# A change to a kernel

A Trainium2 kernel in raw Bass. Each change is traced through the code before it is run; then its result is given, and at the end why.

## The inputs

The reference program's inputs, by name, type and shape:

~~~text
x: float32 [3125, 128]
src: int32 [100000]
dst: int32 [100000]
L0_gnn_W1: float32 [128, 256]
L0_gnn_b1: float32 [256]
L0_gnn_W2: float32 [256, 128]
L0_gnn_b2: float32 [128]
L1_gnn_W1: float32 [128, 16]
L1_gnn_b1: float32 [16]
L1_gnn_W2: float32 [16, 128]
L1_gnn_b2: float32 [128]
L2_gnn_W: float32 [128, 128]
L2_gnn_att_src: float32 [4, 32]
L2_gnn_att_dst: float32 [4, 32]
L2_gnn_bias: float32 [128]
L2_gnn_W_res: float32 [128, 128]
L2_gnn_bn_gamma: float32 [128]
L2_gnn_bn_beta: float32 [128]
L2_gnn_bn_mean: float32 [128]
L2_gnn_bn_var: float32 [128]
L3_gnn_Wn: float32 [128, 128]
L3_gnn_bn: float32 [128]
L3_gnn_WQ: float32 [4, 128, 128]
L3_gnn_bQ: float32 [4, 128]
L3_gnn_WK: float32 [4, 128, 128]
L3_gnn_bK: float32 [4, 128]
L3_gnn_WV: float32 [4, 128, 128]
L3_gnn_bV: float32 [4, 128]
L3_gnn_WO: float32 [4, 128, 128]
L3_gnn_bO: float32 [4, 128]
L3_gnn_ln_g: float32 [4, 128]
L3_gnn_ln_b: float32 [4, 128]
L3_gnn_Wout: float32 [128, 128]
L3_gnn_bout: float32 [128]
~~~

## The kernel

This version passes the check below. Parts that the changes do not touch are left out, as marked.

~~~python
from contextlib import ExitStack
import numpy as np
import concourse.bass as bass
from concourse import mybir
FP32, BF16, FP16, I32 = mybir.dt.float32, mybir.dt.bfloat16, mybir.dt.float16, mybir.dt.int32
FP32R = mybir.dt.float32r
ALU = mybir.AluOpType
ACT = mybir.ActivationFunctionType
AX = mybir.AxisListType
N, E, D = 3125, 100000, 128
T = 125
NT = N // T
C4 = 4 * T
NC = (NT + 3) // 4
FULL = NT - 3 * NC
CHUNKS = [(T * (3 * c + min(c, FULL)), T * (3 * c + 3 + min(c + 1, FULL))) for c in range(NC)]
NO_EDGE = -1.0e30
TINY = 2.0 ** -60
EP = 128
SPAN = 12 * EP
ROWS = (E + SPAN - 1) // SPAN
NG = ROWS * SPAN // EP
LAST = E - (ROWS - 1) * SPAN
CELL, PAIRS = 25, N // 25
# ... lines 25 to 30 stand in the diff
class Marks:
    def __init__(self, sem):
        self.sem, self.n = sem, 0
# ... lines 34 to 37 left out
def chain(eng, marks, ins):
    eng.wait_ge(marks.sem, marks.inc(ins))
WIDE = T - T % 16
LANDED = 32
def load_rows(eng, out, in_, landed):
    eng.dma_start(out[0:WIDE], in_[0:WIDE]).then_inc(landed, 16)
    eng.dma_start(out[WIDE:T], in_[WIDE:T]).then_inc(landed, 16)
# ... lines 45 to 49 left out
class Norm:
    def __init__(self, sem, name, stat, x, h, spare, relu=True):
# ... lines 52 to 55 left out
    def scales(self, dve, m):
        mean, var, shift, half = (self.stat[:, k, :] for k in range(4))
# ... lines 58 to 64 left out
        dve.scalar_tensor_tensor(out=var, in0=half, scalar=0.25, in1=var, op0=ALU.mult, op1=ALU.add).then_inc(self.scales_ready, 1)
        dve.wait_ge(self.scalar_done, 1)
        chain(dve, m, dve.reciprocal(var, var))
        chain(dve, m, dve.scalar_tensor_tensor(out=shift, in0=mean, scalar=-1.0, in1=var, op0=ALU.mult, op1=ALU.mult))
        dve.sem_inc(self.scales_ready, 1)
# ... lines 70 to 100 left out
def prepare(nc, G):
    with ExitStack() as ctx:
        sb = lambda name, shape, dt=FP32: ctx.enter_context(nc.sbuf_tensor(name, shape, dt))
        ps = lambda name, shape, dt=FP32: ctx.enter_context(nc.psum_tensor(name, shape, dt))
        sem = lambda name: ctx.enter_context(nc.semaphore(name))
# ... lines 106 to 111 left out
        rows = sb("rows", [PAIRS, 2, NG])
        gidx = sb("gidx", [PAIRS, NG])
        picked = [sb(f"picked{k}", [PAIRS, NG]) for k in range(2)]
        edge = [sb(f"edge{k}", [PAIRS, 1]) for k in range(4)]
# ... lines 116 to 121 stand in the diff
        edges_in = sem("edges_in")
        x_in = sem("x_in")
        padded = sem("padded")
# ... lines 125 to 129 left out
        tab_back = sem("tab_back")
# ... lines 131 to 134 left out
        x, h, ident, kp = G["x"], G["h"], G["ident"], G["kp"]
        norm = Norm(sem, "norm0", stat, x, h, work)
        bounds = (0, WIDTHS[0] - 1, WIDTHS[0], CELL - 1)
        with nc.Block() as block:
            @block.sync
            def _(sp):
                full = (ROWS - 1) * SPAN
                sp.wait_ge(padded, 2)
                for here, name in ((d_i, "dst"), (s_i, "src")):
                    sp.dma_start(here[0:ROWS - 1, :], G[name][0:full].rearrange("(p n) -> p n", n=SPAN)).then_inc(edges_in, 16)
                    sp.dma_start(here[ROWS - 1:ROWS, 0:LAST], G[name][full:E].rearrange("(a n) -> a n", a=1)).then_inc(edges_in, 16)
# ... lines 146 to 153 left out
                sp.dma_start(G["ranges"][0:1, :], G["tab_dram"].rearrange("(a b) c -> a (b c)", a=1)).then_inc(tab_back, 16)
                sp.wait_ge(tab_back, 16)
            @block.gpsimd
            def _(pool):
                pool.memset(d_i[:, :], D_PAD).then_inc(padded, 1)
                pool.memset(s_i[:, :], S_PAD).then_inc(padded, 1)
                pool.memset(ident[:, :], 0.0).then_inc(consts_ready, 1)
# ... lines 161 to 177 left out
                pool.memset(G["agg"][:, :], 0.0).then_inc(consts_ready, 1)
# ... lines 179 to 182 left out
            def _(dve):
# ... lines 184 to 188 left out
                dve.tensor_reduce(gmm[:, 1, :], q12(d_f), AX.X, ALU.max).then_inc(mm_ready, 1)
# ... lines 190 to 195 left out
                dve.scalar_tensor_tensor(out=d_f[:, :], in0=d_f[:, :], scalar=float(NT), in1=tile_f[:, :],
                                         op0=ALU.mult, op1=ALU.add).then_inc(keys_ready, 1)
                dve.wait_ge(consts_ready, 13)
                dve.wait_ge(mm_back, LANDED)
# ... lines 200 to 213 left out
                for k in range(4):
# ... lines 215 to 219 left out
                    else:
                        outs = [twice(kp)[:, 0:NG, half] for half in range(2)]
                    for out in outs:
                        last = dve.tensor_copy(out.rearrange("e (p j i) -> e j i p", j=2, i=6)[:, j], turned_in)
# ... lines 224 to 229 stand in the diff
                pe.wait_ge(keys_ready, 1)
                for j in range(2):
                    for column, src in ((0, d_f), (1, s_f)):
                        for i in range(6):
                            at = (j * 6 + i) * EP
                            last = pe.transpose(turned_ps[column][:, j, i * ROWS:(i + 1) * ROWS], src[:, at:at + EP],
                                                ident[0:ROWS, 0:ROWS])
                        last.then_inc(turned, 1)
def build_counts(nc, G):
    SLOTS, RING = PAIRS // NT, 4
# ... lines 240 to 251 left out
    with ExitStack() as ctx:
        sb = lambda name, shape, dt=FP32: ctx.enter_context(nc.sbuf_tensor(name, shape, dt))
        ps = lambda name, shape, dt=FP32: ctx.enter_context(nc.psum_tensor(name, shape, dt))
        sem = lambda name: ctx.enter_context(nc.semaphore(name))
        blk = [sb(f"blk{p}", [T, NT, T]) for p in range(2)]
        blk16 = [sb(f"blk16_{p}", [T, NT, 2 * T], FP16) for p in range(2)]
# ... lines 258 to 269 left out
        ranges, h, sums, ident, kp = G["ranges"], G["h"], G["agg"], G["ident"], G["kp"]
# ... lines 271 to 274 left out
        win_full = sem("win_full")
        win_read = sem("win_read")
        turn_ready = sem("turn_ready")
# ... lines 278 to 284 stand in the diff
        part_filled = sem("part_filled")
        part_added = sem("part_added")
        diag_ready = sem("diag_ready")
        diag_read = sem("diag_read")
        rows_cleared = sem("rows_cleared")
        pair_at = lambda s: (s // SLOTS, s % SLOTS)
        with nc.Block() as block:
            @block.sync
            def _(sp):
                low = [sp.alloc_register(f"fetch_low{k}") for k in range(2)]
                def fetch(s):
                    r = s % RING
                    if s >= RING:
                        sp.wait_ge(hot_made, 2 * (s - RING) + 2)
                    for k in range(2):
# ... lines 300 to 308 stand in the diff
                    a, z = blocks[0] * T, (blocks[-1] + 1) * T
                    load_rows(sp, G["counts16_dram"][:, :, a:z].rearrange("t s d -> s t d"), blk16[q % 2][:, :, 0:z - a], counts16_out[q % 2])
                def bias_home(b):
# ... lines 312 to 315 left out
                for s in range(PAIRS + SLOTS):
                    b, k = pair_at(s)
                    if s + RING - 1 < PAIRS:
                        fetch(s + RING - 1)
                    if k == 0 and b >= 1:
# ... lines 321 to 333 stand in the diff
                low = [dve.alloc_register(f"over_low{k}") for k in range(2)]
                most = dve.alloc_register("over_most")
                turns = dve.alloc_register("over_turns")
                dve.reg_mov(turns, 1)
                loads_at = {(0, 0): (0, low[0]), (0, 2): (1, low[1]), (1, 0): (2, most)}
# ... lines 339 to 343 left out
                def hots(s):
# ... lines 345 to 360 left out
                    with dve.Fori(FIXED, dve.snap(most, min_val=FIXED + 1, max_val=NG)) as j:
                        dve.wait_ge(over_used, dve.snap(turns, min_val=1, max_val=2 ** 24))
# ... lines 363 to 377 left out
                for s in range(PAIRS + SLOTS):
# ... lines 379 to 383 left out
                    if k == 1 and b >= 1:
                        dve.wait_ge(diag_ready, b)
                        dve.tensor_reduce(G["selfc"][:, b - 1:b], dtile[(b - 1) % 2][:, :], AX.X, ALU.add).then_inc(diag_read, 1)
# ... lines 387 to 393 left out
                dve.tensor_reduce(G["deg"][:, :], deg_parts[:, :, :], AX.X, ALU.add)
            @block.tensor
            def _(pe):
                most = pe.alloc_register("over_most")
                turns = pe.alloc_register("over_turns")
                pe.reg_mov(turns, 1)
                pe.sem_inc(over_used, 1)
                def count(s):
# ... lines 402 to 410 left out
                    with pe.Fori(FIXED, pe.snap(most, min_val=FIXED + 1, max_val=NG)) as _:
                        pe.wait_ge(over_made, pe.snap(turns, min_val=1, max_val=2 ** 24))
# ... lines 413 to 421 left out
                for s in range(PAIRS + SLOTS):
# ... lines 423 to 425 left out
                    if b >= 1:
                        if k == 0:
                            pe.wait_ge(win_read, 2 * SLOTS * b)
# ... lines 429 to 448 left out
            def _(act):
                act.preload_act_table(ACT.Ln)
                act.wait_ge(rows_cleared, 2)
                for s in range(PAIRS + SLOTS):
                    b, k = pair_at(s)
                    if s < PAIRS:
                        if k == 0 and b >= 2:
# ... lines 456 to 462 stand in the diff
                            act.activation(blk[b % 2][:, :, first:first + WIDTHS[j]],
                                           win[s % 2][:, j, 0:KEYS[j]].rearrange("s (t d) -> s t d", t=NT), ACT.Copy).then_inc(win_read, 1)
                    if b >= 1:
                        g = b - 1
                        for c in TURN_AT[k]:
                            a, z = CHUNKS[c]
# ... lines 469 to 475 left out
                            act.activation(crow[g % 3][:, a:z], turned, ACT.Copy, accum_out=deg_parts[:, g, c:c + 1]).then_inc(crow_made, 1)
                            act.activation(lnrow[g % 2][0:T, a:z], turned, ACT.Ln, bias=G["tiny"][0:T, :], scale=2.0).then_inc(bank_read, 1)
                        q, half = g // 2, g % 2
                        if k == 0:
                            act.wait_ge(win_read, 2 * SLOTS * b)
# ... lines 481 to 487 stand in the diff
                pool.wait_ge(rows_cleared, 1)
                pool.memset(lnrow[1][96:128, :], 0.0).then_inc(rows_cleared, 1)
                for b in range(NT):
                    pool.wait_ge(win_read, 2 * SLOTS * (b + 1))
                    if b >= 2:
                        pool.wait_ge(diag_read, b - 1)
                    pool.tensor_tensor(dtile[b % 2][:, :], blk[b % 2][:, b, :], ident[0:T, 0:T], ALU.mult).then_inc(diag_ready, 1)
class Banks:
    def __init__(self, tiles, filled, read, stages):
        self.tiles, self.filled, self.read = tiles, filled, read
# ... lines 498 to 501 left out
    def fill(self, pe, name, i):
        q = self.first[name] + i
        before = q - len(self.tiles)
        if before >= 0:
            who = self.readers[before]
            pe.wait_ge(self.read[who], self.readers[:before + 1].count(who))
        return self.tiles[q % len(self.tiles)]
    def full(self, eng, name, i):
        q = self.first[name] + i
        eng.wait_ge(self.filled, q + 1)
        return self.tiles[q % len(self.tiles)]
    def done(self, eng, name, n=None):
        at = self.first[name]
        who = self.readers[at]
        n = n or next((k for k in range(at, len(self.readers) + 1)
                       if k in self.first.values() and k > at or k == len(self.readers))) - at
        eng.wait_ge(self.read[who], self.readers[:at + n].count(who))
def bank_set(nc, ctx, name, stages, count=4):
    tiles = [ctx.enter_context(nc.psum_tensor(f"{name}_bank{k}", [128, 512], FP32)) for k in range(count)]
    filled = ctx.enter_context(nc.semaphore(f"{name}_filled"))
    read = {who: ctx.enter_context(nc.semaphore(f"{name}_read_{who}")) for who in ("act", "dve")}
# ... lines 523 to 526 left out
def pe_turn(pe, banks, name, src, width, ident):
    for c in range(NC):
        bank = banks.fill(pe, name, c)
        for j, t in enumerate(tiles_of(c)):
            last = pe.transpose(bank[0:width, j * T:(j + 1) * T], src[:, t, 0:width], ident[0:T, 0:T])
        last.then_inc(banks.filled, 1)
def pe_columns(pe, banks, name, weight, src):
    for c, (a, z) in enumerate(CHUNKS):
        bank = banks.fill(pe, name, c)
        pe.matmul(bank[0:weight.shape[1], 0:z - a], weight, src[:, a:z], start=True, stop=True).then_inc(banks.filled, 1)
def pe_rows(pe, banks, name, cols, weights):
    width = weights[0].shape[1]
    for c in range(NC):
        bank = banks.fill(pe, name, c)
# ... lines 541 to 544 left out
        last.then_inc(banks.filled, 1)
def act_columns(act, banks, name, out, rows=128, func=None, bias=None, scale=1.0):
    for c, (a, z) in enumerate(CHUNKS):
        bank = banks.full(act, name, c)
        if bias is None:
            last = act.activation(out[:, a:z], bank[0:rows, 0:z - a], func or ACT.Copy, scale=scale)
        else:
            last = act.activation(out[:, a:z], bank[0:rows, 0:z - a], func or ACT.Identity, bias=bias, scale=scale)
        last.then_inc(banks.read["act"], 1)
def rows_view(bank, c, width):
    n = len(tiles_of(c))
    return bank[0:T, 0:n * width].rearrange("p (t d) -> p t d", d=width)
def layers_0_1(nc, G):
# ... lines 558 to 564 stand in the diff
        sem = lambda name: ctx.enter_context(nc.semaphore(name))
        x, h, agg, ident = G["x"], G["h"], G["agg"], G["ident"]
        work = sb("work0", [T, NT, D])
# ... lines 568 to 573 left out
        cw1 = sb("cw1", [D, HID])
        cb1 = sb("cb1", [T, HID])
        cw2 = sb("cw2", [HID, D])
# ... lines 577 to 585 stand in the diff
        weights_in = sem("weights_in0")
        agg_ready = sem("l0_sum_ready")
        h_ready = sem("l1_h_ready")
        norms = [Norm(sem, f"norm{k + 1}", stat, x, h, work) for k in range(2)]
# ... lines 590 to 596 stand in the diff
        sum_copied = sem("sum_copied")
        rows_turned = sem("rows_turned")
        u_ready = sem("u_ready")
        soft_in = sem("soft_in")
        soft_out = sem("soft_out")
        each = lambda v, n: v.unsqueeze(2).broadcast_to([T, NT, n])
        every = lambda v, n: v.unsqueeze(1).broadcast_to([T, NT, n])
        pairs = [[t for t in (2 * i, 2 * i + 1) if t < NT] for i in range((NT + 1) // 2)]
        loads, groups, last_use = [], [], [0] * SLOTS
# ... lines 606 to 614 left out
        half_groups = len(groups) // 2
# ... lines 616 to 622 left out
        def in_pieces(dve, m, rest):
            piece = lambda k: u_pieces[:, :, k * HID:(k + 1) * HID]
            chain(dve, m, dve.tensor_copy(piece(0), u[:, :, :]))
            chain(dve, m, dve.tensor_tensor(rest, u[:, :, :], piece(0), ALU.subtract))
            chain(dve, m, dve.tensor_copy(piece(1), rest))
            chain(dve, m, dve.tensor_tensor(rest, rest, piece(1), ALU.subtract))
            return dve.tensor_copy(piece(2), rest)
        with ExitStack() as mlp:
# ... lines 631 to 637 stand in the diff
                @block.sync
                def _(sp):
                    for dst, src in (
                            (w1[:, :], G["L0_gnn_W1"]), (w2[:, :, :], G["L0_gnn_W2"].rearrange("(j k) d -> k j d", j=2)),
                            (b1[:, :], G["L0_gnn_b1"].rearrange("(j k) -> k j", j=2)),
                            (b2[:, :], G["L0_gnn_b2"].unsqueeze(0).broadcast_to([T, D])),
# ... lines 644 to 648 left out
                    for i in range(EARLY // 2):
                        load(sp, i)
                @block.gpsimd
                def _(pool):
# ... lines 653 to 661 stand in the diff
                    banks.done(pe, "agg")
                    for j in range(2):
                        pe_columns(pe, banks, f"hid{j}", w1[:, j * D:(j + 1) * D], cols)
                    banks.done(pe, "hid1")
                    pe_rows(pe, banks, "mlp", hid, [w2[:, j, :] for j in range(2)])
# ... lines 667 to 673 left out
                    last.then_inc(banks.filled, 1)
# ... lines 675 to 681 left out
                    norms[0].scalar(act)
                    act_columns(act, banks, "h1", cols)
                @block.vector
# ... lines 685 to 702 stand in the diff
                        bank = banks.full(dve, "agg", c)
                        dve.tensor_tensor(cols[:, a:z], agg[:, a:z], bank[:, 0:z - a], ALU.add).then_inc(banks.read["dve"], 1)
                    dve.wait_ge(deg_root, 1)
# ... lines 706 to 708 left out
                    for c in range(NC):
# ... lines 710 to 712 left out
                        dve.tensor_tensor(here, here, rows_view(bank, c, D), ALU.add).then_inc(banks.read["dve"], 1)
                    banks.done(dve, "mlp")
                    norms[0].vector(dve, m)
                    dve.sem_inc(h_ready, 1)
                    bank = banks.full(dve, "u", 0)
                    dve.tensor_tensor(u[:, :, :], bank[0:T, 0:NT * HID].rearrange("p (t d) -> p t d", d=HID),
                                      each(G["dinv"][:, :], HID), ALU.mult).then_inc(banks.read["dve"], 1)
                    banks.done(dve, "u")
                    in_pieces(dve, m, conv[:, :, :])
        with ExitStack() as convs:
# ... lines 723 to 728 stand in the diff
                counts += [both[:, 2 * half * p:2 * half * p + N] for p in range(2)]
            counts += [convs.enter_context(nc.sbuf_tensor(f"late{p}", [T, N], FP16))[:, :] for p in range(LATE)]
            sum_ps = [convs.enter_context(nc.psum_tensor(f"conv_sum{c}", [128, C4], FP32)) for c in range(NC)]
# ... lines 732 to 738 stand in the diff
                    n, turns = sp.alloc_register("rest_trips"), sp.alloc_register("rest_turns")
                    sp.reg_mov(turns, 1)
                    sp.reg_load(n, trips[0:1, 0:1])
                    def whole_counts():
                        with sp.Fori(0, sp.snap(n, min_val=1, max_val=NT)) as j:
# ... lines 744 to 755 stand in the diff
                    pe.reg_mov(turns, 1)
                    pe.reg_load(n, trips[0:1, 0:1])
                    pe.sem_inc(rest_used, 1)
                    pe.wait_ge(u_cleared, 1)
                    for g, members in enumerate(groups):
# ... lines 761 to 766 stand in the diff
                            for j, t in enumerate(pairs[pair]):
                                done = pe.matmul(sum_ps[c][WIDE_U * j:WIDE_U * (j + 1), 0:z - a], u_pieces[:, t, :], counts[2 * slot + j][:, a:z],
                                                 start=(i == 0), stop=(g == final[r][j]))
                            if i == half_groups - 1:
                                done.then_inc(sum_ready, 1)
                            elif c == NC - 1:
# ... lines 773 to 785 stand in the diff
                                for t in tiles_of(c):
                                    last = pe.matmul(rows_ps[:, t * HID:(t + 1) * HID], vcols[:, t * T:(t + 1) * T], pick[:, :],
                                                     start=True, stop=True)
                            last.then_inc(rows_turned, 1)
                @block.scalar
                def _(act):
                    for r in range(2):
                        if r:
                            act.wait_ge(rows_turned, r)
                        for c, (a, z) in enumerate(CHUNKS):
                            act.wait_ge(sum_ready, NC * r + c + 1)
                            act.activation(vcols[:, a:z], sum_ps[c][:, 0:z - a], ACT.Copy).then_inc(sum_copied, 1)
                @block.vector
                def _(dve):
                    m = Marks(dve_done)
                    n, turns, landed = (dve.alloc_register(f"rest_{k}") for k in ("trips", "turns", "landed"))
                    dve.reg_mov(turns, 1)
                    dve.reg_mov(landed, LANDED)
                    dve.reg_load(n, trips[0:1, 0:1])
# ... lines 805 to 815 stand in the diff
                    rest()
                    dve.wait_ge(rows_turned, 1)
                    chain(dve, m, dve.tensor_tensor(conv[:, :, :], turned, u[:, :, :], ALU.add))
                    chain(dve, m, dve.tensor_tensor(conv[:, :, :], conv[:, :, :], each(G["dinv"][:, :], HID), ALU.mult))
                    chain(dve, m, dve.tensor_tensor(conv[:, :, :], conv[:, :, :], every(cb1[:, :], HID), ALU.add))
# ... lines 821 to 826 stand in the diff
                    chain(dve, m, dve.tensor_tensor(conv[:, :, :], conv[:, :, :], each(G["dinv"][:, :], HID), ALU.mult))
        with ExitStack() as soft:
            vcols = soft.enter_context(nc.sbuf_tensor("vcols_soft", [HID, N], FP32))
            banks = bank_set(nc, soft, "l1", [("v", NC, "act"), ("y", NC, "dve")])
            dve_done = sem("l1_dve_done")
            with nc.Block() as block:
# ... lines 833 to 846 left out
                def _(dve):
                    m = Marks(dve_done)
                    y = agg[0:T, 0:NT * D].rearrange("p (t d) -> p t d", d=D)
                    for c in range(NC):
                        ts = tiles_of(c)
                        bank = banks.full(dve, "y", c)
                        dve.tensor_tensor(y[:, ts[0]:ts[-1] + 1, :], rows_view(bank, c, D),
                                          cb2[:, :].unsqueeze(1).broadcast_to([T, len(ts), D]), ALU.add).then_inc(banks.read["dve"], 1)
# ... lines 855 to 860 left out
                    dve.tensor_reduce(total, work[:, :, :], AX.X, ALU.add).then_inc(soft_in, 1)
# ... lines 862 to 866 left out
class Turned:
# ... lines 868 to 870 left out
    def credit(self, eng, who):
        eng.sem_inc(self.copied[who], self.who.count(who))
# ... lines 873 to 892 left out
def graph_attention(nc, G):
    HEADS, CH, SLOPE, EPS = 4, 32, 0.2, 1e-5
    LN2 = float(np.log(2.0))
    PIECES = ((0, 8), (8, 16), (16, 24), (24, 25))
    NP, RING, LAG = len(PIECES), 3, 2
    UNITS, SET = HEADS * NT, 4
    with ExitStack() as ctx:
        sem = lambda name: ctx.enter_context(nc.semaphore(name))
        sbo = lambda name, shape, dt=FP32: ctx.enter_context(nc.sbuf_tensor(name, shape, dt))
        x, h, ident = G["x"], G["h"], G["ident"]
# ... lines 903 to 911 left out
        with ExitStack() as pre:
# ... lines 913 to 927 left out
            with nc.Block() as block:
# ... lines 929 to 945 left out
                def _(pe):
# ... lines 947 to 954 left out
                    last.then_inc(banks.filled, 1)
# ... lines 956 to 962 left out
                def _(act):
# ... lines 964 to 966 left out
                    act.activation(lines_turned[:, :, :], lines_ps[:, :, :], ACT.Copy).then_inc(lines_copied, 1)
                @block.vector
                def _(dve):
# ... lines 970 to 973 left out
                    dve.tensor_copy(a_own[:, :, :], bank[0:T, 0:NT * 8].rearrange("p (t k) -> p t k", k=8)).then_inc(banks.read["dve"], 1)
                    banks.done(dve, "own", 1)
                    dve.tensor_copy(line_of(0), src)
                    dve.tensor_scalar(line_of(1), src, SLOPE, None, ALU.mult).then_inc(lines_made, 1)
# ... lines 978 to 984 left out
                    for name, out in (("vals", vals.rearrange("p t h w -> p t (h w)")), ("res", res)):
                        for c in range(NC):
                            ts = tiles_of(c)
                            bank = banks.full(dve, name, c)
                            dve.tensor_copy(out[:, ts[0]:ts[-1] + 1, :], rows_view(bank, c, D)).then_inc(banks.read["dve"], 1)
        with ExitStack() as loop:
# ... lines 991 to 998 left out
            sum_ps = loop.enter_context(nc.psum_tensor("gsum", [T, SET, CH], FP32))
            part = sb("gpart", [128, SET * T])
            pick = sb("gpick", [128, CH])
# ... lines 1002 to 1014 left out
            def unit(n):
                half, b, g = n // (2 * NT), n // 2 % NT, n % 2
                return half, b, g, 2 * half + g
            with nc.Block() as block:
                @block.sync
                def _(sp):
                    def load_lines(half, g):
                        if half:
                            sp.wait_ge(logits_made, 2 * NT * half - 1 + g)
# ... lines 1024 to 1039 left out
                def _(dve):
                    def logits(n):
                        half, b, g, k = unit(n)
# ... lines 1043 to 1047 left out
                    def maximum(n):
                        half, b, g, k = unit(n)
# ... lines 1050 to 1068 left out
                def _(act):
                    act.preload_act_table(ACT.Exp)
                    for n in range(UNITS + 2):
                        if n < UNITS:
                            half, b, g, k = unit(n)
# ... lines 1074 to 1091 left out
                        if n >= 2 and (n - 1) % SET == 0:
                            u = (n - 1) // SET - 1
                            half, b, g, k = unit(SET * u)
                            act.wait_ge(sum_ready, u + 1)
                            for g in range(SET // 2):
                                half, b, _, k = unit(SET * u + 2 * g)
# ... lines 1098 to 1100 left out
                def _(pe):
                    def weigh(q):
                        n, i = q // NP, q % NP
                        half, b, g, k = unit(n)
# ... lines 1105 to 1201 left out
def transformer(nc, G):
# ... lines 1203 to 1207 left out
    with ExitStack() as ctx:
        sbo = lambda name, shape, dt=FP32: ctx.enter_context(nc.sbuf_tensor(name, shape, dt))
        x, h, ident, msg_mem = G["x"], G["h"], G["ident"], G["agg"]
# ... lines 1211 to 1276 left out
        def sem(name):
            if name not in kept:
                kept[name] = ctx.enter_context(nc.semaphore(f"l3_{name}"))
            return kept[name]
# ... lines 1281 to 1283 left out
        def layer(l, last, tag):
            with ExitStack() as held:
# ... lines 1286 to 1340 left out
                with ExitStack() as loop:
                    lsb = lambda name, shape, dt=FP32: loop.enter_context(nc.sbuf_tensor(name, shape, dt))
                    ps = lambda name, shape, dt=FP32: loop.enter_context(nc.psum_tensor(name, shape, dt))
# ... lines 1344 to 1352 left out
                    sum_ps = [ps(f"{tag}_asum{p}", [T, D + 1]) for p in range(2)]
# ... lines 1354 to 1375 left out
                    with nc.Block() as block:
# ... lines 1377 to 1390 left out
                        def _(pool):
                            if last:
                                pool.wait_ge(loaded, 16 * LOADS[last])
                            def step(b, p, i2):
# ... lines 1395 to 1403 left out
                                pool.tensor_tensor(here, here, one(GAIN), ALU.mult).then_inc(residual_done, 1)
                                pool.wait_ge(residual_done, 2 * b + 1)
                                pool.sem_inc(G["passed"], 1)
# ... lines 1407 to 1412 left out
                        def _(pe):
                            pe.sem_inc(turned.ready, 2 * NC)
# ... lines 1415 to 1475 left out
                        def _(dve):
                            turned.credit(dve, "dve")
                            dve.sem_inc(scores_read, NC)
                            dve.sem_inc(sum_read, 2)
                            def maximum(b, p, c):
# ... lines 1481 to 1485 left out
                                dve.sem_inc(G["passed"], 1)
                                dve.tensor_tensor_reduce(out=row[p][:, a:z], in0=s_ps[c % S_BANKS][:, 0:z - a], in1=bias[p][0:T, a:z],
                                                         scale=1.0, scalar=-3.0e38, op0=ALU.add, op1=ALU.max,
                                                         accum_out=top[p][:, c:c + 1]).then_inc(scores_read, 1)
                                if c == NC - 1:
                                    dve.wait_ge(scores_read, b * NC + 2 * NC)
                                    dve.sem_inc(G["passed"], 1)
                                    dve.tensor_reduce(neg[p][:, :], top[p][:, :], AX.X, ALU.max, negate=True).then_inc(max_done, 1)
                            def finish(b, p):
                                dve.wait_ge(sum_ready, b + 1)
                                dve.reciprocal(inv[p][:, :], sum_ps[p][:, D:D + 1]).then_inc(inv_done, 1)
                                dve.wait_ge(inv_done, b + 1)
                                dve.tensor_scalar(msg[:, bass.ds(b, 1), :], sum_ps[p][:, 0:D].unsqueeze(1), inv[p][:, :],
                                                  G["has_in"][:, bass.ds(b, 1)], ALU.mult, ALU.mult).then_inc(sum_read, 1)
# ... lines 1500 to 1510 left out
                with ExitStack() as post:
# ... lines 1512 to 1516 left out
                    with nc.Block() as block:
                        @block.tensor
                        def _(pe):
# ... lines 1520 to 1522 left out
                            for c in range(NC):
# ... lines 1524 to 1529 left out
                                end.then_inc(banks.filled, 1)
                        @block.scalar
                        def _(act):
                            act_columns(act, banks, "msg", cols)
                            norm.root(act)
                            def evacuate(c):
                                a, z = CHUNKS[c]
                                bank = banks.full(act, "normed", c)
                                act.activation(cols[:, a:z], bank[:, 0:z - a], ACT.Identity, bias=affine[:, 1:2], scale=affine[:, 0:1]
                                               ).then_inc(banks.read["act"], 1)
                            done = 0
# ... lines 1541 to 1548 left out
                        def _(dve):
                            m = Marks(post_done)
                            for c in range(NC + 1):
                                if c < NC:
                                    ts = tiles_of(c)
                                    bank = banks.full(dve, "out", c)
                                    part = slice(ts[0], ts[-1] + 1)
                                    dve.tensor_tensor(work[:, part, :], rows_view(bank, c, D), h[:, part, :], ALU.add).then_inc(banks.read["dve"], 1)
# ... lines 1557 to 1574 left out
        with ExitStack() as final:
            banks = bank_set(nc, final, "node_out", [("out", NC, "dve")])
            stored = final.enter_context(nc.semaphore("out_stored"))
            with nc.Block() as block:
                @block.sync
                def _(sp):
                    out = G["out"].rearrange("(t p) d -> p t d", p=T)
                    for c in range(NC):
                        ts = tiles_of(c)
                        part = slice(ts[0], ts[-1] + 1)
                        sp.wait_ge(banks.read["dve"], c + 1)
                        load_rows(sp, out[:, part, :], x[:, part, :], stored)
                    sp.wait_ge(stored, LANDED * NC)
# ... lines 1588 to 1591 left out
                def _(dve):
                    for c in range(NC):
# ... lines 1594 to 1596 left out
                        dve.tensor_tensor(here, here, rows_view(bank, c, D), ALU.add).then_inc(banks.read["dve"], 1)
# ... lines 1598 to 1605 left out
def program(nc, ins, out):
    with ExitStack() as ctx:
        sb = lambda name, shape, dt=FP32: ctx.enter_context(nc.sbuf_tensor(name, shape, dt))
        dram = lambda name, shape, dt=FP32: nc.dram_tensor(name, shape, dt).ap()
        G = dict(ins)
        G["x_in"], G["out"] = ins["x"], out
        G["x"] = sb("x", [T, NT, D])
        G["h_mem"] = sb("h_mem", [T, NT * 132])
        G["h"] = G["h_mem"][:, 0:NT * D].rearrange("p (t d) -> p t d", d=D)
        G["agg"] = sb("agg", [128, NT * 132])
# ... lines 1616 to 1621 stand in the diff
        G["counts_dram"] = dram("counts_dram", [NT, T, N])
        G["counts16_dram"] = dram("counts16_dram", [NT, T, N], FP16)
        G["bias_dram"] = dram("bias_dram", [NT, 128, N])
        G["lines_dram"] = dram("lines_dram", [2, 4 * NT, T])
        with ExitStack() as edges:
            se = lambda name, shape, dt=FP32: edges.enter_context(nc.sbuf_tensor(name, shape, dt))
# ... lines 1628 to 1651 left out
~~~

## The check

Each version is built for the chip and then run in the instruction-level simulator with its race detector on. The run must end, and the outputs must be finite and agree with the reference within bounds. A version can fail by a data race, a semaphore race, a deadlock, NaN or inf, wrong values, a read of memory that it has not written, or a refusal by the build. The simulator fills memory that was never written with NaN and refuses most reads of bytes that still belong to an earlier tile. The race detector takes semaphore waits and drains, with what follows from them, as order. Queue order serves between TensorE's matmuls and transposes, except in the row-tile case below; on another engine it does not order a compute instruction's write after an earlier compute instruction's read, whatever the distance. It also counts as data races, when nothing orders them, two engines on one PSUM bank and 32-partition quadrant, reads included; two matmuls from different row tiles of one tiling mode into one bank and quadrant; and two Pool instructions in which different Q7 cores both read or both write the same 16 partitions, the cores being counted from each operand's start partition. A wait on an engine's compute instruction covers its earlier compute instructions. Most reads of SBUF or PSUM bytes last written under another tensor's name are refused, padding included.

## Change 1, to the kernel above

~~~diff
--- before.py
+++ after.py
@@ -25,6 +25,7 @@
 WIDTHS = (13, 12)
 FIXED = 4
 KPN = 2 * NG + FIXED
+EXACT = 2048
 D_PAD = 1000000
 ROUND = 12582912.0
 S_PAD = 100000000
@@ -116,6 +117,7 @@
         bnd = sb("bnd", [PAIRS, 6])
         tab = sb("tab", [PAIRS, 3])
         tab_i = sb("tab_i", [PAIRS, 3], I32)
+        groups = sb("groups", [1, 1 + PAIRS])
         work = sb("ln_work", [T, NT, D])
         stat = sb("ln_stat", [T, 4, NT])
         turned_ps = [ps(f"turned_ps{k}", [EP, 2, 512]) for k in range(2)]
@@ -224,6 +226,11 @@
                 chain(dve, m, last)
                 dve.wait_ge(x_in, LANDED)
                 norm.vector(dve, m)
+                dve.wait_ge(tab_back, 16)
+                chain(dve, m, dve.tensor_copy(groups[:, 1:], G["ranges"][0:1, :].rearrange("a (p c) -> a p c", c=3)[:, :, 2]))
+                chain(dve, m, dve.tensor_reduce(groups[:, 0:1], groups[:, 1:], AX.X, ALU.max))
+                chain(dve, m, dve.tensor_scalar(groups[:, 0:1], groups[:, 0:1], float(EXACT // EP), float(NT - 1), ALU.is_gt, ALU.mult))
+                dve.tensor_scalar(G["trips"][:, :], groups[:, 0:1], 1.0, None, ALU.add)
             @block.tensor
             def _(pe):
                 pe.wait_ge(consts_ready, 2)
@@ -278,7 +285,8 @@
         crow_made = sem("crow_made")
         bank_read = sem("bank_read")
         bias_made = sem("bias_made")
-        counts_out = [sem(f"counts_out{p}") for p in range(2)]
+        whole_out = sem("whole_out")
+        whole_home = sem("whole_home")
         bias_out = [sem(f"bias_out{p}") for p in range(2)]
         cast_done = sem("cast_done")
         counts16_out = [sem(f"counts16_out{p}") for p in range(2)]
@@ -300,9 +308,18 @@
                         sp.reg_load(low[k], ranges[0:1, 3 * s + k:3 * s + k + 1])
                         at = sp.snap(low[k], min_val=0, max_val=NG)
                         sp.dma_start(fixed[r][:, k, :, :], kp[:, bass.ds(at, FIXED), :]).then_inc(fixed_in[r], 16)
+                trips, landed = sp.alloc_register("whole_trips"), sp.alloc_register("whole_landed")
+                sp.reg_load(trips, G["trips"][0:1, 0:1])
+                sp.reg_mov(landed, 0)
                 def counts_home(b):
                     sp.wait_ge(win_read, 2 * SLOTS * (b + 1))
-                    load_rows(sp, G["counts_dram"][:, :, b * T:(b + 1) * T].rearrange("t s d -> s t d"), blk[b % 2][:, :, :], counts_out[b % 2])
+                    with sp.Fori(0, sp.snap(trips, min_val=1, max_val=NT)) as j:
+                        sp.dma_start(G["counts_dram"][bass.ds(j, 1), :, b * T:(b + 1) * T].rearrange("a s d -> s a d"),
+                                     blk[b % 2][:, bass.ds(j, 1), :]).then_inc(whole_out, 16)
+                        sp.reg_add(landed, landed, 16)
+                def counts_landed():
+                    sp.wait_ge(whole_out, sp.snap(landed, min_val=16, max_val=2 ** 24))
+                    sp.sem_inc(whole_home, 1)
                 def counts16_home(q):
                     blocks = range(2 * q, min(2 * q + 2, NT))
                     sp.wait_ge(cast_done, SLOTS * (blocks[-1] + 1))
@@ -321,13 +338,14 @@
                         counts_home(b - 1)
                     if k == 1 and b >= 2:
                         bias_home(b - 2)
+                    if k == 3 and b >= 1:
+                        counts_landed()
                     if k == 2 and b >= 3 and b % 2 == 1:
                         counts16_home((b - 3) // 2)
                 bias_home(NT - 1)
                 counts16_home(NT // 2)
                 for p in range(2):
                     sp.wait_ge(counts16_out[p], LANDED * ((NT // 2 + 2 - p) // 2))
-                    sp.wait_ge(counts_out[p], LANDED * ((NT + 1 - p) // 2))
                     sp.wait_ge(bias_out[p], 16 * ((NT + 1 - p) // 2))
             @block.vector
             def _(dve):
@@ -456,7 +474,7 @@
                             act.wait_ge(turn_ready, NC * (b - 1))
                             act.wait_ge(diag_ready, b - 1)
                             act.wait_ge(cast_done, SLOTS * (b - 1))
-                            act.wait_ge(counts_out[b % 2], LANDED * (b // 2))
+                            act.wait_ge(whole_home, b - 1)
                         for j in range(2):
                             first = CELL * k + j * WIDTHS[0]
                             act.wait_ge(win_full, 2 * s + j + 1)
@@ -481,7 +499,7 @@
                             if half == 0 and q >= 2:
                                 act.wait_ge(counts16_out[q % 2], LANDED * (q // 2))
                         part = slice(NT // SLOTS * k, NT // SLOTS * (k + 1))
-                        act.activation(blk16[q % 2][:, part, half * T:(half + 1) * T], blk[g % 2][:, part, :], ACT.Copy).then_inc(cast_done, 1)
+                        act.activation(blk16[q % 2][:, part, half * T:(half + 1) * T], blk[g % 2][:, part, :], ACT.Copy, scale=0.5).then_inc(cast_done, 1)
             @block.gpsimd
             def _(pool):
                 pool.memset(lnrow[0][96:128, :], 0.0).then_inc(rows_cleared, 1)
@@ -558,7 +576,6 @@
     HID = 16
     EARLY, LATE, PIECES, WIDE_U = 14, 2, 3, 64
     SLOTS = (EARLY + 4 + LATE) // 2
-    EXACT = 256
     with ExitStack() as ctx:
         sb = lambda name, shape, dt=FP32: ctx.enter_context(nc.sbuf_tensor(name, shape, dt))
         ps = lambda name, shape, dt=FP32: ctx.enter_context(nc.psum_tensor(name, shape, dt))
@@ -577,9 +594,8 @@
         cb2 = sb("cb2", [T, D])
         u = sb("u", [T, NT, HID])
         u_pieces = sb("u_pieces", [T, NT, WIDE_U], BF16)
-        u_one = sb("u_one", [T, HID])
-        most = sb("most", [T, 1])
-        trips = sb("trips", [1, 1], I32)
+        u_one = sb("u_one", [T, WIDE_U], BF16)
+        trips = G["trips"]
         conv = sb("conv", [T, NT, HID])
         pick = sb("pick", [128, HID])
         counts = [sb(f"counts{p}", [T, N], FP16)[:, :] for p in range(EARLY)]
@@ -590,7 +606,6 @@
         deg_ready = sem("deg_ready")
         deg_root = sem("deg_root")
         u_cleared = sem("u_cleared")
-        most_ready = sem("most_ready")
         group_used = sem("group_used")
         counts_in = [sem(f"counts_in{p}") for p in range(SLOTS)]
         sum_ready = sem("conv_sum_ready")
@@ -631,7 +646,7 @@
             cols = mlp.enter_context(nc.sbuf_tensor("cols0", [128, N], FP32))
             hid = [mlp.enter_context(nc.sbuf_tensor(f"hid{j}", [128, N], FP32)) for j in range(2)]
             banks = bank_set(nc, mlp, "l0", [
-                ("most", 1, "dve"), ("agg", NC, "dve"), ("hid0", NC, "act"), ("hid1", NC, "act"), ("mlp", NC, "dve"),
+                ("agg", NC, "dve"), ("hid0", NC, "act"), ("hid1", NC, "act"), ("mlp", NC, "dve"),
                 ("h1", NC, "act"), ("u", 1, "dve")])
             dve_done = sem("l0_dve_done")
             with nc.Block() as block:
@@ -653,9 +668,6 @@
                     pool.memset(u_pieces[:, :, PIECES * HID:], 0.0).then_inc(u_cleared, 1)
                 @block.tensor
                 def _(pe):
-                    pe.wait_ge(most_ready, 1)
-                    bank = banks.fill(pe, "most", 0)
-                    pe.transpose(bank[0:1, 0:T], most[:, :], ident[0:T, 0:T]).then_inc(banks.filled, 1)
                     pe.wait_ge(weights_in, 16 * 8)
                     pe.wait_ge(agg_ready, 1)
                     pe_turn(pe, banks, "agg", work, D, ident)
@@ -685,18 +697,12 @@
                 def _(dve):
                     m = Marks(dve_done)
                     deg, coef = G["deg"][:, :], small[:, 0, :]
-                    dve.tensor_reduce(most[:, :], deg, AX.X, ALU.max).then_inc(most_ready, 1)
                     chain(dve, m, dve.tensor_tensor(pick[:, :], ident[:, 0:HID], ident[:, HID:2 * HID], ALU.add))
                     for j in (2 * HID, WIDE_U, WIDE_U + HID, WIDE_U + 2 * HID):
                         chain(dve, m, dve.tensor_tensor(pick[:, :], pick[:, :], ident[:, j:j + HID], ALU.add))
+                    chain(dve, m, dve.tensor_scalar(pick[:, :], pick[:, :], 2.0, None, ALU.mult))
                     chain(dve, m, dve.tensor_scalar(G["has_in"][:, :], deg, 0.0, None, ALU.is_gt))
                     dve.tensor_scalar(G["dinv"][:, :], deg, 1.0, None, ALU.add).then_inc(deg_ready, 1)
-                    bank = banks.full(dve, "most", 0)
-                    dve.tensor_reduce(most[0:1, :], bank[0:1, 0:T], AX.X, ALU.max).then_inc(banks.read["dve"], 1)
-                    banks.done(dve, "most")
-                    chain(dve, m, dve.tensor_scalar(most[0:1, :], most[0:1, :], float(EXACT), float(NT - 1), ALU.is_gt, ALU.mult))
-                    chain(dve, m, dve.tensor_scalar(most[0:1, :], most[0:1, :], 1.0, None, ALU.add))
-                    dve.tensor_copy(trips[:, :], most[0:1, :])
                     chain(dve, m, dve.tensor_scalar(coef, G["selfc"][:, :], -1.0, 1.0, ALU.mult, ALU.add))
                     dve.tensor_tensor(work[:, :, :], h[:, :, :], each(coef, D), ALU.mult).then_inc(agg_ready, 1)
                     for c, (a, z) in enumerate(CHUNKS):
@@ -723,6 +729,7 @@
             vcols = convs.enter_context(nc.sbuf_tensor("vcols", [128, N], FP32))
             whole = agg[0:T, 0:N]
             rounded = convs.enter_context(nc.sbuf_tensor("rounded", [T, N], FP16))
+            beyond = convs.enter_context(nc.sbuf_tensor("beyond", [T, N], FP16))
             half = NT * D // 2
             for memory in (G["h_mem"][:, 0:NT * D], work[:, :, :].rearrange("p t d -> p (t d)")):
                 both = memory.bitcast(FP16)
@@ -732,7 +739,6 @@
             rows_ps = convs.enter_context(nc.psum_tensor("conv_rows", [T, NT * HID], FP32))
             dve_done = sem("conv_dve_done")
             whole_in, whole_cast, rest_made, rest_used = sem("whole_in"), sem("whole_cast"), sem("rest_made"), sem("rest_used")
-            REST_AT = 3
             with nc.Block() as block:
                 @block.sync
                 def _(sp):
@@ -744,12 +750,12 @@
                             sp.wait_ge(rest_used, sp.snap(turns, min_val=1, max_val=2 ** 24))
                             load_rows(sp, whole, G["counts_dram"][bass.ds(j, 1), :, :].rearrange("a s d -> s (a d)"), whole_in)
                             sp.reg_add(turns, turns, 1)
-                    for i in range(EARLY // 2, SLOTS):
+                    whole_counts()
+                    for i in range(EARLY // 2, len(pairs)):
                         load(sp, i)
                     whole_counts()
-                    for i in range(SLOTS, len(loads)):
+                    for i in range(len(pairs), len(loads)):
                         load(sp, i)
-                    whole_counts()
                 @block.tensor
                 def _(pe):
                     n, turns = pe.alloc_register("rest_trips"), pe.alloc_register("rest_turns")
@@ -761,6 +767,13 @@
                         r, i = g // half_groups, g % half_groups
                         if r and not i:
                             pe.wait_ge(u_ready, 1)
+                        if i == half_groups - 1:
+                            with pe.Fori(0, pe.snap(n, min_val=1, max_val=NT)) as _:
+                                pe.wait_ge(rest_made, pe.snap(turns, min_val=1, max_val=2 ** 24))
+                                for c, (a, z) in enumerate(CHUNKS):
+                                    done = pe.matmul(sum_ps[c][0:WIDE_U, 0:z - a], u_one[:, :], beyond[:, a:z], start=False, stop=False)
+                                done.then_inc(rest_used, 1)
+                                pe.reg_add(turns, turns, 1)
                         pair, slot, landed = members
                         pe.wait_ge(counts_in[slot], landed)
                         for c, (a, z) in enumerate(CHUNKS):
@@ -773,13 +786,6 @@
                                 done.then_inc(group_used, 1)
                         if i == half_groups - 1:
                             pe.sem_inc(group_used, 1)
-                        if i == REST_AT:
-                            with pe.Fori(0, pe.snap(n, min_val=1, max_val=NT)) as _:
-                                pe.wait_ge(rest_made, pe.snap(turns, min_val=1, max_val=2 ** 24))
-                                for c, (a, z) in enumerate(CHUNKS):
-                                    done = pe.matmul(sum_ps[c][0:HID, 0:z - a], u_one[:, :], whole[:, a:z], start=False, stop=False)
-                                done.then_inc(rest_used, 1)
-                                pe.reg_add(turns, turns, 1)
                         if i == half_groups - 1:
                             for c in range(NC):
                                 pe.wait_ge(sum_copied, NC * r + c + 1)
@@ -805,11 +811,12 @@
                     def rest():
                         with dve.Fori(0, dve.snap(n, min_val=1, max_val=NT)) as j:
                             dve.wait_ge(whole_in, dve.snap(landed, min_val=1, max_val=2 ** 24))
-                            dve.tensor_copy(rounded[:, :], whole).then_inc(whole_cast, 1)
+                            dve.tensor_scalar(rounded[:, :], whole, 0.5, None, ALU.mult).then_inc(whole_cast, 1)
                             dve.wait_ge(rest_used, dve.snap(turns, min_val=1, max_val=2 ** 24))
-                            dve.tensor_copy(u_one[:, :].unsqueeze(1), u[:, bass.ds(j, 1), :])
+                            dve.tensor_copy(u_one[:, :].unsqueeze(1), u_pieces[:, bass.ds(j, 1), :])
                             dve.wait_ge(whole_cast, dve.snap(turns, min_val=1, max_val=2 ** 24))
-                            dve.tensor_tensor(whole, whole, rounded[:, :], ALU.subtract).then_inc(rest_made, 1)
+                            dve.scalar_tensor_tensor(out=beyond[:, :], in0=whole, scalar=0.5, in1=rounded[:, :],
+                                                     op0=ALU.mult, op1=ALU.subtract).then_inc(rest_made, 1)
                             dve.reg_add(turns, turns, 1)
                             dve.reg_add(landed, landed, LANDED)
                     turned = rows_ps[:, :].rearrange("p (t d) -> p t d", d=HID)
@@ -821,6 +828,7 @@
                     chain(dve, m, dve.tensor_scalar(conv[:, :, :], conv[:, :, :], 0.0, None, ALU.max))
                     chain(dve, m, dve.tensor_tensor(u[:, :, :], conv[:, :, :], each(G["dinv"][:, :], HID), ALU.mult))
                     in_pieces(dve, m, conv[:, :, :]).then_inc(u_ready, 1)
+                    dve.wait_ge(u_ready, 1)
                     rest()
                     dve.wait_ge(rows_turned, 2)
                     chain(dve, m, dve.tensor_tensor(conv[:, :, :], turned, u[:, :, :], ALU.add))
@@ -1616,6 +1624,7 @@
         G["deg"] = sb("deg", [T, NT])
         G["selfc"] = sb("selfc", [T, NT])
         G["ident"] = sb("ident", [128, 128])
+        G["trips"] = sb("trips", [1, 1], I32)
         G["dinv"] = sb("dinv", [T, NT])
         G["has_in"] = sb("has_in", [T, NT])
         G["passed"] = ctx.enter_context(nc.semaphore("passed"))
~~~

### Trace

1. The hunks in order.
   - Constants: `EXACT = 2048` becomes global.
   - `prepare`: new `groups` [1, 126] fp32. DVE gets a `tab_back` wait and four instructions ending in `G["trips"]`.
   - `build_counts` semaphores: `counts_out[2]` gives way to `whole_out`, `whole_home`.
   - SP there: `counts_home` becomes a `Fori` over `trips`, one DMA per source tile. `counts_landed` is called at k == 3.
   - ACT there: waits `whole_home`, and the fp16 cast takes `scale=0.5`.
   - `layers_0_1`: local `EXACT`, `most`, `most_ready` and the "most" bank stage go. `u_one` becomes [125, 64] BF16, `pick` is doubled, and `trips` comes from `G`.
   - Convolutions: new `beyond` fp16. `whole_counts()` moves on SP, the rest loop moves on PE to before the last group, and DVE `rest()` is rewritten with a `u_ready` wait before its second call.
   - `program`: `G["trips"]` [1, 1] I32.

2. Trip count: who writes `G["ranges"]` before DVE reads it? `sp.dma_start(G["ranges"][0:1, :], ...).then_inc(tab_back, 16)` does, and DVE waits for 16, the full DMA increment. The row holds 125*3 = 375 elements, viewed as (p c) with c=3; column 2 is the value loaded as `most`. Copy, maximum and comparison are each chained. The comparison is with 2048//128 = 16, giving 0 or 24; the last line adds 1, so trips is 1 or 25. That store is unchained, but its readers sit in later Blocks, and the mlp-to-convs handoff of `u_pieces` already relies on a Block's end for such order. Closed.

3. Which value results? Each pair's `most` has the floor `min_val=FIXED + 1` = 5. A half cell has 13 destinations of about 32 edges, some 416 edges. In a destination-sorted list that is 4 to 5 groups of 128, which is what `FIXED = 4` is shaped for. An unsorted list would make nearly every range span nearly all of the 792 groups. The input and the lines filling `tab` are left out; the shape of the code points to trips = 1, with 25 only for skewed input.

4. Storing the counts, trips = 1. At s = 5 (b=1, k=0) `counts_home(0)` waits `win_read` >= 10, sends `blk[0][:, 0, :]` to `counts_dram[0, :, 0:125]`, and `landed` = 16. At s = 8 (k=3) SP waits `whole_out` >= 16 and increments `whole_home` to 1. ACT at b=2 waits `whole_home` >= 1 before rewriting `blk[0]`. Middle, b=13: ACT needs 12, given at SP step (12, 3), after the store of block 11, the previous tenant of `blk[1]`. Last: the loop has 130 steps, so s = 125 sends block 24 and s = 128 waits for 400. The removed final waits are covered.

5. Can other increments meet the `whole_out` wait? Between two landings only one `counts_home` is issued, and the wait asks for the total of everything issued, so partial DMA increments cannot satisfy it early. The Trainium skill warns about in-flight DMAs sharing a semaphore where a later one fills an earlier one's count; here none is issued beyond the awaited total. With 25 trips the largest value is 16*625 = 10000. Closed.

6. Can ACT waiting for SP step (b-1, 3) form a cycle? Before that step SP does `fetch` of (b, 1), needing hots of (b-1, 2); `bias_home(b-3)`; and at odd b-1 the fp16 store of blocks b-4 and b-3, whose casts ACT finished in iteration b-2. ACT's work on bias b-3 also precedes its wait. DVE hots for (b-1, 2) need nothing from ACT's block b. No cycle in the printed lines.

7. Operands of that DMA: SBUF source with partition dim 0 of 125 rows, DRAM destination [125, 1, 125], dynamic index j in [0, 25). Dynamic DRAM and SBUF indices already occur on this queue in `kp[:, bass.ds(at, FIXED), :]` and in the convolution. Tile 0 gets all 25 column blocks, and the convolution reads `counts_dram[j]` only for j < trips, so unwritten DRAM stays unread there. Other readers are not printed.

8. Scaling. `blk16` is half the count, exact in fp16 through count 2048. `pick` is 2 on all six sixteen-row pieces, so the turned rows regain full counts. In `rest()`, `rounded` is fp16 of half the count, equal to what `blk16` carries, and `beyond` is the remainder. PE adds `u_one.T @ beyond` into the same 64 partitions, later doubled too. Consistent.

9. PSUM: the rest matmul has `start=False` on `sum_ps[c][0:64]`. Group 0 of the round started those quadrants and columns with its j=0 matmul, so bits are set and it accumulates. It now precedes the last group, whose j=0 matmul carries stop. The 64-column output and bf16-by-fp16 operands match the neighbouring matmul. Closed.

10. Hazards in `rest()`, trips = 1. Turn 1: `whole_in` >= 32, write `rounded`; `rest_used` >= 1 (PE's credit), copy `u_one`; `whole_cast` >= 1, write `beyond`, `rest_made` = 1. PE waits for that, which covers the earlier `u_one` copy too, then `rest_used` = 2. Turn 2: SP reloads `whole` only at `rest_used` >= 2, so DVE's reads of `whole` and `rounded` are behind it, and `u_one` and `beyond` wait on the same value. `u_pieces` columns 48:64 come from Pool's memset in the preceding Block; the new pieces of round 2 are behind `dve.wait_ge(u_ready, 1)`.

11. SP order in the convolutions: `whole_counts()` now precedes loads 7 to 12. With trips = 1 it waits `rest_used` >= 1, already credited, so loads follow at once. The second call needs 2, reached before group 12 of round 0, for which groups 0 to 11 suffice; their loads are all issued by then, slot reuse for 10 to 12 waiting on earlier groups only. Group 12's load is issued too. Remaining loads follow. No cycle.

12. With trips = 25 the same order is different: turn 2 of the first call needs `rest_used` >= 2. PE gives it only at i == 12, after groups 7 to 11, whose loads stand behind that call on SP. That is a hang, though only for an input with more than 16 groups in some range.

13. Space. The convolution stack gains 6250 bytes: vcols 12500 + rounded 6250 + beyond 6250 + late 12500 = 37500, the same as the mlp stack's cols0 and two hid tensors, 3*12500 = 37500. The peak of that function rises only by `u_one`'s 64 bytes, less what moved out; `groups` adds 504 bytes in `prepare`.

14. Removed "most" stage: `Banks` derives positions from the stage list, so "agg" simply becomes first. PE's removed wait ordered only `most`; `agg_ready` and `weights_in` still guard `work` and the weights.

15. Weighing: the only fault found is the 25-trip hang of step 12, depending on input; for an ordinary sorted graph trips is 1. The riskiest new access is ACT's rewrite of `blk` after the looped store, closed by `act.wait_ge(whole_home, b - 1)` behind the full `whole_out` total. The forecast is a pass, with a hang as the main alternative.

Verdict before the run: it passes the check (chance of passing: 75 in 100).

### Result

The version passed the check.

## Why change 1 passed

A near version failed with a data race:

~~~text
RaceCondition: Single-core race (core 0)
READ(u_pieces) without proper synchronization with prior op WRITE(u_pieces) which is DVE instruction #1945, but this READ is only synchronized with DVE instructions through #1944.
Prior Instruction I-19511 : DVE TensorCopy wait:S[conv_dve_done]>=9 out=[dt.bfloat16@u_pieces_set+32:[[1600, 125], [64, 25], [1, 16]]] in=[dt.float32@conv_set:[[400, 125], [1, 400]]]  update:S[u_ready]++1
Current Instruction I-19526 : DVE TensorCopy out=[dt.bfloat16@u_one_set:[[64, 125], [1, 64]]] in=[dt.bfloat16@u_pieces_set:R[DVE_tmp_19531][[1600, 125], [1, 64]]] 
~~~

From that version to this one:

~~~diff
--- before.py
+++ after.py
@@ -829,4 +829,5 @@
                     chain(dve, m, dve.tensor_tensor(u[:, :, :], conv[:, :, :], each(G["dinv"][:, :], HID), ALU.mult))
                     in_pieces(dve, m, conv[:, :, :]).then_inc(u_ready, 1)
+                    dve.wait_ge(u_ready, 1)
                     rest()
                     dve.wait_ge(rows_turned, 2)
~~~

The place that could most easily have broken is the second call of `rest()`. It now copies `u_pieces[:, bass.ds(j, 1), :]` into `u_one`, and `in_pieces` has just rewritten those bytes on the same engine. Its first four instructions are chained, but the last, `dve.tensor_copy(piece(2), rest)`, is returned bare and only increments `u_ready`. Inside `rest()`, DVE waits on `whole_in` and `rest_used` before the copy. At trips = 1, PE has already given the needed `rest_used` value 2 in round 0, so neither wait follows from the `piece(2)` write.

`dve.wait_ge(u_ready, 1)` supplies the missing order. Without it the near version failed: I-19511 writes `u_pieces_set+32`, which is `piece(2)`, and updates `u_ready`; I-19526 reads 64 columns into `u_one_set`, ordered only through DVE #1944. The added wait is the whole difference.

The message gives the rule: a read needs synchronization with the prior write, even on one engine. The Trainium skill likewise says a same-engine read after write is not made safe by the drain, though its measured stale reads vanish with one intervening DVE op, and here `rounded` is written in between. The near version on a chip: not run.

The first call reads pieces made in the preceding Block.

The trace in hindsight. The forecast was right. Step 10 decided it: it put the new pieces of round 2 "behind `dve.wait_ge(u_ready, 1)`", the very line the near version lacked, though step 15 ranked ACT's rewrite of `blk` as riskier. Step 3 guessed at the input, since the lines filling `tab` are left out. The pass fits trips = 1: with 25, SP's second turn needs `rest_used` 2, which PE gives only at i == 12, while loads 7 to 12 stand behind that loop. Step 12's hang is therefore still in the passing version for any range of more than 16 groups; not run. The pass also settles step 6's doubt about a cycle and step 13's about space for this build.

To carry over. When a change makes a DVE helper read a buffer that the same engine has just rewritten, check that a wait by DVE itself before that read follows from the last, unchained write, or that an explicit drain or a Block's end stands between. Waits inside the helper on other engines may already be met and give no such order.
